# A change to a kernel

A Trainium2 kernel in raw Bass. Each change is traced through the code before it is run; then its result is given, and at the end why.

## The inputs

From the reference program:

~~~python
kernel_name = 'mk_gps_d2_gnn_r8_6b84e8'
~~~

The reference program's inputs, by name, type and shape:

~~~text
x: float32 [1250, 768]
src: int32 [20000]
dst: int32 [20000]
L0_gnn_W: float32 [64, 64]
L0_gnn_attn_l: float32 [1, 12, 64]
L0_gnn_attn_r: float32 [1, 12, 64]
L0_gnn_W_res: float32 [64, 64]
L0_mix_w_qkv: float32 [768, 2304]
L0_mix_w_proj: float32 [768, 768]
L0_mix_b_proj: float32 [768]
L0_ffn_router_w: float32 [8, 768]
L0_ffn_router_b: float32 [8]
L0_ffn_expert_w: float32 [8, 768, 768]
L0_ffn_expert_b: float32 [8, 768]
L1_gnn_W1: float32 [768, 768]
L1_gnn_b1: float32 [768]
L1_gnn_W2: float32 [768, 768]
L1_gnn_b2: float32 [768]
L1_mix_w_qkv: float32 [768, 2304]
L1_mix_w_proj: float32 [768, 768]
L1_mix_b_proj: float32 [768]
L1_ffn_Wg: float32 [8, 768]
L1_ffn_bg: float32 [8]
L1_ffn_W1: float32 [8, 768, 384]
L1_ffn_b1: float32 [8, 384]
L1_ffn_W2: float32 [8, 384, 768]
L1_ffn_b2: float32 [8, 768]
~~~

## The kernel

This version passes the check below. Parts that the changes do not touch are left out, as marked.

~~~python
import concourse.bass as bass
from concourse import mybir
F32 = mybir.dt.float32
FR = mybir.dt.float32r
BF16 = mybir.dt.bfloat16
F16 = mybir.dt.float16
I32 = mybir.dt.int32
U32 = mybir.dt.uint32
ALU = mybir.AluOpType
ACT = mybir.ActivationFunctionType
AX = mybir.AxisListType
P = 128
N = 1250
NT, T = 10, 125
C = 768
KC = C // P
# ... lines 17 to 23 left out
NE = 8
# ... lines 25 to 39 left out
ROUND_P = float(3 << 29)
SLOTS = 6
TURNS = -(-ET // SLOTS)
ETP = TURNS * SLOTS
WSLOTS = 6
DEN_AT = {3: (1, 3), 7: (5, 7), 9: (9,)}
RSLOTS = 3
DCH = [(0, 4), (4, 4), (8, 2)]
# ... lines 48 to 54 stand in the diff
class Jobs:
    def __init__(self):
        self.owner, self.at = [], {}
    def add(self, name, owners):
        self.at[name] = len(self.owner)
        self.owner += owners
    def filled(self, m):
        return sum(o is not None for o in self.owner[:m + 1])
    def emptied(self, who, m):
        return sum(o == who for o in self.owner[:m + 1])
def plan_jobs():
# ... lines 66 to 90 left out
    for L in (1, 2, 3):
# ... lines 92 to 97 left out
        else:
# ... lines 99 to 102 left out
                for t in (2 * c + 2, 2 * c + 3):
                    if t < NT:
                        j.add(f"lnt2_{t}", [a] * 2)
                j.add(f"q1b_{c}", [a] * 3)
            j.add("k1", [a] * 18)
            j.add("v1", [v] * 18)
            j.add("dinv", [v] * 3)
            j.add("proj1", [v] * 20)
# ... lines 111 to 123 stand in the diff
    J = plan_jobs()
    cursor = [(nc.sbuf_base + 63) // 32 * 32]
    def sb(name, shape, dt=F32):
        n = 1
        for s in shape[1:]:
            n *= s
        n *= 2 if dt in (BF16, F16) else 4
        t = nc.alloc_sbuf_tensor_at(name, shape, dt, offset=cursor[0])
        cursor[0] += (n + 31) // 32 * 32
        return t[:]
    PS = nc.alloc_psum_tensor("PS", [P, 8, 512], F32)[:]
    X = sb("X", [T, NT, C])
    xt_base = cursor[0]
    XT = sb("XT", [P, KC, N])
    at_base = cursor[0]
    AT = sb("AT", [T, NT, N], FR)
    ident = sb("ident", [P, P])
# ... lines 141 to 150 left out
    pref = sb("pref", [T, NE])
    pcol = sb("pcol", [P, 1])
    k128 = sb("k128", [T, 32])
    tq = sb("tq", [T, NT])
    io128 = sb("io128", [T, P], BF16)
    before = sb("before", [T, T], BF16)
    onesb = sb("onesb", [T, T], BF16)
    runs = sb("runs", [T, NE, NT])
# ... lines 159 to 165 stand in the diff
    base = cursor[0]
    top = nc.sbuf_usable_end // 32 * 32
    cursor[0] = top - XNB * C * 4
    XN = sb("XN", [T, XNB, C])
    cursor[0] = top - XNB * C * 4
    ARW = sb("ARW", [AR, N])
    cursor[0] = top - XNB * C * 4
    pref_i = sb("pref_i", [T, NE], I32)
# ... lines 174 to 177 left out
    cursor[0] = top - XNB * C * 4 - 8192
# ... lines 179 to 189 left out
    cursor[0] = base
# ... lines 191 to 196 left out
    cursor[0] = small
    QT = sb("QT", [P, KC, N])
    cursor[0] = at_base
# ... lines 200 to 205 left out
    cursor[0] = base
    RBS1 = sb("RB_1", [T, 2, DMAX])
    cursor[0] = base
    iota_i = sb("iota_i", [P, N], I32)
    iota = sb("iota", [P, N], F16)
    OHA = sb("OHA", [T, SLOTS // 2, N], BF16)
    OHD = sb("OHD", [T, SLOTS, T], BF16)
    zeros = sb("zeros", [T, P], BF16)
    AROW = sb("AROW", [T, 2, N])
    cursor[0] = rb_base = base + 5024 + 4 * 2 * DMAX * 4 + 2 * DMAX * 4 + 4 * P * 4 + 64
    RBS = [sb("RB_0", [T, 2, DMAX])]
# ... lines 217 to 222 stand in the diff
    assert cursor[0] <= ut_base + 4 * DMAX * 4
    OHS = [OHA[:, k] for k in range(SLOTS // 2)] + [OHB[:, k] for k in range(SLOTS // 2)]
    cursor[0] = top - XNB * C * 4 - 8192 - 3904
    WBD = sb("WBD", [P, 2 * P])
    gidx = sb("gidx", [80, 2, NT])
    gidx_i = sb("gidx_i", [80, 2, NT], I32)
    tidx = sb("tidx", [80, 2])
# ... lines 230 to 237 left out
    cursor[0] = base + 5024
# ... lines 239 to 243 left out
    cursor[0] = top - XNB * C * 4 - 8192
# ... lines 245 to 247 left out
    cursor[0] = small
    RS = sb("RS", [T, 10, NT, NE])
    R1 = sb("R1", [T, 8, NT])
    SEL = sb("SEL", [T, NE, NT], BF16)
    SUMS = sb("SUMS", [T, NE, NT], BF16)
    CG = sb("CG", [T, NE, NT])
    EB4 = sb("EB4", [T, 4, NE])
    POS = sb("POS", [T, NT, 2])
# ... lines 256 to 261 stand in the diff
    DROW = sb("DROW", [1, N])
    TOK = sb("TOK", [P, ETC])
    XE = sb("XE", [1, ETC, NE])
    XT1 = sb("XT1", [1, 4, ETC])
    TAB = sb("TAB", [1, 3, ETC], I32)
    IDXF = sb("IDXF", [P, 2])
    IDX = sb("IDX", [P, 2], U32)
    EBB1 = sb("EBB1", [P, NE, C])
    assert cursor[0] <= top - XNB * C * 4
    cursor[0] = xt_base
# ... lines 272 to 275 left out
    cursor[0] = at_base
# ... lines 277 to 281 left out
    cursor[0] = small
# ... lines 283 to 288 left out
    cursor[0] = yg_base
    BB1 = sb("BB1", [T, 2, C])
    assert cursor[0] <= top - XNB * C * 4
    cursor[0] = top - XNB * C * 4 - YB[3] * C * 4
# ... lines 293 to 295 left out
    cursor[0] = gt_base
    SQQ = sb("SQQ", [P, 2, KC, len(QC)])
    SQK = sb("SQK", [P, 2, KC, 3])
    S4 = sb("S4", [P, 4, KC])
    SC = sb("SC", [P, 6, KC])
    assert cursor[0] <= gt_base + NT * 2 * H * 4
    EBB = {1: EBB1, 3: EBB3}
    cursor[0] = base + KC * C * 4
    HH = sb("HH", [T, 2, NT, C], FR)
# ... lines 305 to 310 stand in the diff
    cursor[0] = hf_base
    DG = sb("DG", [T, NT, T])
    assert cursor[0] <= top - XNB * C * 4
    cursor[0] = top - 5024
    DB = sb("DB", [P, N])
    sem = nc.alloc_semaphore
    x_in = [sem(f"x_in{g}") for g in range(len(XGROUPS))]
    e_in, gw_in, c_in = sem("e_in"), sem("gw_in"), sem("c_in")
    w_in = [sem("w_in0"), sem("w_in1")]
    consts = sem("consts")
    pe_filled, act_emptied, dve_emptied = sem("pe_filled"), sem("act_emptied"), sem("dve_emptied")
    ln_var, ln_std, xn_ready = sem("ln_var"), sem("ln_std"), sem("xn_ready")
    wide_ready, edge_f, ranged, table_ready = sem("wide_ready"), sem("edge_f"), sem("ranged"), sem("table_ready")
    oh_ready, oh_free, acc_done, arow_ready, tr_filled, tr_emptied = (sem(s) for s in (
        "oh_ready", "oh_free", "acc_done", "arow_ready", "tr_filled", "tr_emptied"))
    vz_ready, gmax_ready, arw_ready, r_exp, r_out, f_ready = (sem(s) for s in (
        "vz_ready", "gmax_ready", "arw_ready", "r_exp", "r_out", "f_ready"))
    wbd_ready, wbd_zero, iota_done = sem("wbd_ready"), sem("wbd_zero"), sem("iota_done")
    w_ready, w_left, acc_full, ut_ready, fin_pe, rdn_ready, n1_ready, fin_dve, pool_step = (sem(s) for s in (
        "w_ready", "w_left", "acc_full", "ut_ready", "fin_pe", "rdn_ready", "n1_ready", "fin_dve", "pool_step"))
    rb_in = [sem(f"rb_in{b}") for b in range(RSLOTS)]
    kexp, qexp, kvb_zero = sem("kexp"), sem("qexp"), sem("kvb_zero")
    gexp_in, gexp_out, gates_ready = sem("gexp_in"), sem("gexp_out"), sem("gates_ready")
    w_used, sum_step = sem("w_used"), sem("sum_step")
# ... lines 335 to 342 stand in the diff
    misc_in = sem("misc_in")
    y_cleared = sem("y_cleared")
    stage_done = sem("stage_done")
    xn_out = [sem(f"xn_out{b}") for b in range(XNB)]
    sel_ready, ranked, tab_ready, y_all = sem("sel_ready"), sem("ranked"), sem("tab_ready"), sem("y_all")
    eb_in = sem("eb_in")
    yg_in = {L: [sem(f"yg_in{L}{b}") for b in range(YB[L])] for L in (1, 3)}
    xg_in, turned_n, xgt_ready, y_filled, y_free, ys_out, yg_used, hid_filled, hid_summed, hid_ready, ht_filled, \
        ht_ready = ({L: [sem(f"{n}{L}{b}") for b in range(2)] for L in (1, 3)} for n in (
# ... lines 352 to 357 left out
    def bank(m):
        return PS[:, m % 8, :]
# ... lines 360 to 382 left out
    last = lambda name, n: J.at[name] + n - 1
# ... lines 384 to 387 left out
    def _(sp):
# ... lines 389 to 408 left out
        def unit_left(u):
            sp.wait_ge(pe_filled, J.filled(used[u]))
# ... lines 411 to 433 left out
        for n, (w, b) in enumerate(((rwT, rb), (fgT, fbg))):
            sp.dma_start(RWS[:, n], w.rearrange("(k p) e -> p k e", p=P)).then_inc(small_in, 16)
            sp.dma_start(RBI[:, n], b.partition_broadcast(T)).then_inc(small_in, 16)
# ... lines 437 to 449 left out
        sp.wait_ge(fin_dve, len(UNITS))
# ... lines 451 to 454 left out
        sp.wait_ge(pe_filled, J.filled(J.at["q1a_0"]))
# ... lines 456 to 479 left out
    def _(pool):
        nc.gpsimd.memset(ident, 0.0).then_inc(pool_step, 1)
        pool.wait_ge(pool_step, 1)
        nc.gpsimd.affine_select(out=ident, in_=ident, compare_op=ALU.not_equal, fill=1.0, base=0,
# ... lines 484 to 491 left out
        pool.wait_ge(pe_filled, J.filled(J.at[f"proj0_{NT - 1}"] + 1))
        nc.gpsimd.iota(iota_i, pattern=[[1, N]], base=0, channel_multiplier=0).then_inc(consts, 1)
        pool.wait_ge(w_ready, 2 * NT * len(UNITS))
        for t in range(NT):
            d = AT[:, t, t * T:(t + 1) * T]
            nc.gpsimd.tensor_tensor(d, d.bitcast(F32), ident[0:T, 0:T], ALU.add).then_inc(loops, 1)
# ... lines 498 to 538 left out
    def _(pe):
        def begin(m):
            for k in range(m - 8, -1, -1):
                if k % 8 == m % 8 and J.owner[k]:
                    pe.wait_ge(act_emptied if J.owner[k] == "act" else dve_emptied, J.emptied(J.owner[k], k))
                    break
            return bank(m)
        def transpose_tile(L, t, m):
            pe.wait_ge(xn_ready, L * NT + t + 1)
            for b in range(2):
                ps = begin(m + b)
                for k in range(3):
                    last = nc.tensor.transpose(ps[:, k * T:(k + 1) * T],
                                               XN[:, t % XNB, (3 * b + k) * P:(3 * b + k + 1) * P], ident[0:T, 0:T])
                last.then_inc(pe_filled, 1)
# ... lines 554 to 556 left out
        def rows(m0, lhsT, w, t, halves=2, last_inc=None):
            for b in range(halves):
                ps = begin(m0 + b)
# ... lines 560 to 562 left out
                last.then_inc(pe_filled, 1)
        def columns(m0, w, rhs):
            for q in range(KC):
                for c, (o, n) in enumerate(CH):
                    ps = begin(m0 + 3 * q + c)
# ... lines 568 to 570 left out
                    last.then_inc(pe_filled, 1)
        pe.wait_ge(consts, 1)
        transpose_tile(0, 0, J.at["lnt0_0"])
        for t in range(NT):
            if t + 1 < NT:
                transpose_tile(0, t + 1, J.at[f"lnt0_{t + 1}"])
            pe.wait_ge(act_emptied, J.emptied("act", J.at[f"lnt0_{t}"] + 1))
            m = J.at[f"kv{t}"]
            rows(m, XT, weights(0), t)
            rows(m + 2, XT, weights(1), t)
            if t == 0:
                pe.wait_ge(edge_f, 1)
                ps = begin(J.at["edges"])
                for k in range(4):
                    last = nc.tensor.transpose(ps[0:T, k * 80:(k + 1) * 80], EF[:, k, :], ident[0:80, 0:80])
                last.then_inc(pe_filled, 1)
            if t == 1:
                pe.wait_ge(ranged, 1)
                ps = begin(J.at["spans"])
                for k in range(2):
                    last = nc.tensor.transpose(ps[0:2 * NT, k * 80:(k + 1) * 80],
                                               hit[:, k, :, :].rearrange("p a b -> p (a b)"), ident[0:80, 0:80])
                last.then_inc(pe_filled, 1)
            if t == 2:
                pe.wait_ge(ranged, 2)
                ps = begin(J.at["rng"])
                nc.tensor.transpose(ps[0:1, 0:2 * NT], rng, ident[0:2 * NT, 0:2 * NT]).then_inc(pe_filled, 1)
                pe.wait_ge(gw_in, 48)
                ps = begin(J.at["attn_vec"])
                nc.tensor.matmul(ps[:, 0:2 * H], wide, attn_sb, start=True, stop=True).then_inc(pe_filled, 1)
        pe.wait_ge(vz_ready, 1)
        for b in range(2):
            ps = begin(J.at["att_rows"] + b)
            for k in range(KC):
                for c in range(2):
                    o, n = RCH[2 * b + c]
                    last = nc.tensor.matmul(ps[c * D:c * D + AR, 0:n], vz[:, k, :], XT[:, k, o:o + n], start=(k == 0),
                                            stop=(k == KC - 1), tile_position=(0, c * D))
            last.then_inc(pe_filled, 1)
        pe.wait_ge(dve_emptied, J.emptied("dve", J.at["kvsum"] - 1))
        pe.wait_ge(act_emptied, J.emptied("act", J.at["kvsum"] - 1))
        for p in range(NP):
            ps = begin(J.at["kvsum"] + p)
            for t in range(NT):
                for h in range(2):
                    o = p * P + h * D
                    last = nc.tensor.matmul(ps[h * D:(h + 1) * D, 0:D + 1], KR[:, t, o:o + D], VR[:, t, p, h, :],
                                            start=(t == 0), stop=(t == NT - 1), tile_position=(0, h * D))
            last.then_inc(pe_filled, 1)
        pe.wait_ge(gmax_ready, 1)
        ps = begin(J.at["att_max"])
        nc.tensor.matmul(ps[:, 0:1], sel44, gmax[:, 4:5], start=True, stop=True).then_inc(pe_filled, 1)
        w = weights(2)
        for q in range(KC):
            for c, (o, n) in enumerate(CH):
                ps = begin(J.at[f"q0_{q}"] + c)
                for k in range(KC):
                    last = nc.tensor.matmul(ps[:, 0:n], w[:, k, q * P:(q + 1) * P], XT[:, k, o:o + n],
                                            start=(k == 0), stop=(k == KC - 1))
                last.then_inc(pe_filled, 1)
            if q == 1:
                pe.wait_ge(arw_ready, 1)
                ps = begin(J.at["att_cols"])
                for k in range(NT):
                    last = nc.tensor.transpose(ps[0:T, k * H:(k + 1) * H], ARW[0:H, k * T:(k + 1) * T], ident[0:H, 0:H])
                last.then_inc(pe_filled, 1)
        pe.wait_ge(dve_emptied, J.emptied("dve", J.at[f"q0_{KC - 1}"] + 2))
        def linear(t):
            for b in range(2):
                ps = begin(J.at[f"lin{t}"] + b)
# ... lines 641 to 643 left out
                last.then_inc(pe_filled, 1)
        def turned_rows(t):
            for b in range(2):
                ps = begin(J.at[f"lint{t}"] + b)
                pe.wait_ge(lo_ready, 2 * t + b + 1)
                for k in range(3):
                    last = nc.tensor.transpose(ps[:, k * T:(k + 1) * T], LO[:, t % 3, (3 * b + k) * P:(3 * b + k + 1) * P],
                                               ident[0:T, 0:T])
                last.then_inc(pe_filled, 1)
        def projected(t):
            pe.wait_ge(act_emptied, J.emptied("act", J.at[f"lint{t}"] + 1))
# ... lines 655 to 668 left out
        pe.wait_ge(act_emptied, J.emptied("act", m))
        pe.wait_ge(dve_emptied, J.emptied("dve", m))
        pe.wait_ge(wbd_ready, 64)
        def turn_round(r):
# ... lines 673 to 675 left out
            ps = PS[0:T, 6 + r % 2, :]
            if kind == "ft":
                for k in range(3):
                    last = nc.tensor.matmul(ps[:, k * P:(k + 1) * P], XT[:, 3 * q + k, g * T:(g + 1) * T], WBD[:, 0:P],
                                            start=True, stop=True)
            else:
                if q == 0:
                    pe.wait_ge(arow_ready, 3 * (g + 1))
                for k in range(4 * q, min(4 * q + 4, NT)):
                    last = nc.tensor.transpose(ps[:, (k % 4) * T:(k % 4 + 1) * T], AROW[:, g % 2, k * T:(k + 1) * T],
                                               ident[0:T, 0:T])
            last.then_inc(tr_filled, 1)
        round_of = {key: r for r, key in enumerate(TRR)}
        for g in range(NT):
            n = nc.tensor.value_load(table[0:1, 1, g:g + 1], min_val=2, max_val=TURNS)
            done_before = nc.tensor.value_load(table[0:1, 2, g:g + 1], min_val=0, max_val=TURNS * NT)
            def counted(u, first):
                for k in range(SLOTS):
                    pe.wait_ge(oh_ready, u * (2 * SLOTS) + 2 * k + 2)
                    for c, (o, w) in enumerate(CH):
                        last = nc.tensor.matmul(PS[0:T, 3 * (g % 2) + c, 0:w], OHD[:, k, :], OHS[k][:, o:o + w],
# ... lines 697 to 705 left out
            nc.tensor.matmul(PS[0:T, 3 * (g % 2) + 2, 0:16], zeros[:, 0:T], zeros[:, 0:16], start=False, stop=True,
# ... lines 707 to 714 left out
        def turned_unit(u):
            c, p = UNITS[u]
            t0, nt = DCH[c]
            if u:
                pe.wait_ge(fin_dve, u)
            for i in range(nt):
                t = t0 + i
                nc.tensor.matmul(PS[0:T, 6, i * P:(i + 1) * P], XT[:, p, t * T:(t + 1) * T], WBD[:, P:], start=True, stop=True)
            pe.wait_ge(ut_ready, 2 * u + 2)
            for i in range(nt):
                nc.tensor.matmul(PS[0:T, 5, 2 * i:2 * i + 2], UT[:, u % 2, 1, i * T:(i + 1) * T], pick, start=True, stop=True)
            for i in range(nt):
                last = nc.tensor.transpose(PS[0:T, 4, i * P:(i + 1) * P], UT[:, u % 2, 0, i * T:(i + 1) * T], ident)
            last.then_inc(fin_pe, 1)
        pe.wait_ge(small_in, 64)
        def turned_half(t, b):
# ... lines 731 to 737 stand in the diff
            for k in range(3):
# ... lines 739 to 753 stand in the diff
                k = u * NT + s
                num, den = PS[:, 2 * (u % 2), 0:n], PS[:, 2 * (u % 2) + 1, 0:n]
                if s == 0 and u >= 2:
                    pe.wait_ge(ut_ready, 2 * (u - 2) + 1)
                pe.wait_ge(w_ready, 2 * k + 2)
                for j in range(2):
                    last = nc.tensor.matmul(num[j * D:(j + 1) * D], F[:, s, 2 * p + j, 0:D], WR[k % WSLOTS][:, j, 0:n],
                                            start=(s == 0), stop=(s == NT - 1), tile_position=(0, j * D))
                if s == NT - 1:
                    last.then_inc(acc_full, 1)
                if s == 3 and u >= 2:
                    pe.wait_ge(ut_ready, 2 * (u - 2) + 2)
                for s1 in DEN_AT.get(s, ()):
                    for q in range(4):
                        s2, j = s1 - 1 + q // 2, q % 2
                        last = nc.tensor.matmul(den[32 * q:32 * (q + 1)], F[:, s2, 2 * p + j, DW - 32:DW],
                                                WR[(u * NT + s2) % WSLOTS][:, j, 0:n], start=(s1 == 1), stop=(s1 == NT - 1),
# ... lines 771 to 787 stand in the diff
        def route(L):
            k = 1 if L == 1 else 2
            pe.wait_ge(sel_ready, k)
            ps = begin(J.at[f"rank{L}"])
            n = NT * NE
            nc.tensor.matmul(ps[0:T, 0:n], before, SEL.rearrange("p e t -> p (e t)"), start=True, stop=False)
            nc.tensor.matmul(ps[0:T, 0:n], onesb, SUMS.rearrange("p e t -> p (e t)"), start=False, stop=True)
            nc.tensor.matmul(ps[0:T, n:n + NE], onesb, SUMS[:, :, NT - 1], start=True, stop=True).then_inc(pe_filled, 1)
            ps = begin(J.at[f"tokens{L}"])
# ... lines 797 to 801 left out
            last.then_inc(pe_filled, 1)
            m = J.at[f"tokens{L}"]
            pe.wait_ge(act_emptied, J.emptied("act", m))
            pe.wait_ge(dve_emptied, J.emptied("dve", m))
        def turn(L, n, a, wait_in, copied=None):
# ... lines 807 to 815 left out
            for k in range(KC):
                last = nc.tensor.transpose(PS[:, b0 + k // 3, (k % 3) * P:(k % 3 + 1) * P], XG[:, a, k * P:(k + 1) * P], ident)
# ... lines 818 to 828 left out
        def expert0(n, a, free=None):
# ... lines 830 to 832 left out
            for b in range(2):
                for k in range(KC):
                    last = nc.tensor.matmul(PS[:, 4 + 2 * a + b, 0:HC], XGT[:, a, k, :],
# ... lines 836 to 853 left out
        for c, (o, n) in enumerate(CH):
            ps = begin(J.at["deg_rows"] + c)
            for t in range(NT):
                last = nc.tensor.matmul(ps[:, 0:n], onesr[0:T, :], AT[:, t, o:o + n], start=(t == 0), stop=(t == NT - 1))
            last.then_inc(pe_filled, 1)
        ps = begin(J.at["deg_cols"])
# ... lines 860 to 862 left out
        last.then_inc(pe_filled, 1)
# ... lines 864 to 866 left out
        for c, (o, n) in enumerate(QC):
            pe.wait_ge(act_emptied, J.emptied("act", J.at[f"lnt2_{2 * c + 1}"] + 1))
            for q in range(KC):
# ... lines 870 to 872 left out
                ps = begin(J.at[f"q1a_{c}"] + q if q < 3 else J.at[f"q1b_{c}"] + q - 3)
                for k in range(KC):
                    last = nc.tensor.matmul(ps[:, 0:n], w[:, k, q * P:(q + 1) * P], XT[:, k, o:o + n],
                                            start=(k == 0), stop=(k == KC - 1))
                last.then_inc(pe_filled, 1)
        for n, name in ((1, "k1"), (2, "v1")):
            columns(J.at[name], weights(U_MIX1 + n), XT)
        pe.wait_ge(dg_ready, 1)
        for q in range(3):
            ps = begin(J.at["dinv"] + q)
            for t in range(4 * q, min(4 * q + 4, NT)):
                last = nc.tensor.matmul(ps[:, (t % 4) * T:(t % 4 + 1) * T], ones[0:T, :], DG[:, t, :], start=True, stop=True)
            last.then_inc(pe_filled, 1)
        w = weights(U_MIX1 + 3)
        pe.wait_ge(dve_emptied, J.emptied("dve", J.at["v1"] + 17))
# ... lines 888 to 890 left out
        for t in range(NT):
            rows(J.at["conv1"] + 2 * t, XT, w, t)
        pe.wait_ge(hf_hi, 20)
        pe.wait_ge(hf_used, 20)
        for q in range(KC):
            for c, (o, n) in enumerate(CH):
                ps = begin(J.at["agg1"] + 3 * q + c)
                for s in range(NT):
                    for v in range(2):
                        last = nc.tensor.matmul(ps[:, 0:n], HH[:, v, s, q * P:(q + 1) * P], AT[:, s, o:o + n],
                                                start=(s + v == 0), stop=(s == NT - 1 and v == 1))
                last.then_inc(pe_filled, 1)
        w = weights(U_GCN + 1)
        pe.wait_ge(h1_ready, 18)
# ... lines 905 to 911 stand in the diff
                    for s in range(NT):
                        for v in range(2):
                            last = nc.tensor.matmul(ps[0:T, 0:HC], AT[:, s, t * T:(t + 1) * T],
                                                    HH[:, v, s, b * HC:(b + 1) * HC],
                                                    start=(s + v == 0), stop=(s == NT - 1 and v == 1))
# ... lines 917 to 926 stand in the diff
        over3 = nc.tensor.value_load(TAB[0:1, 2, 1:2], min_val=1, max_val=2)
        FC = FH // P
        def hidden(n, a, copied=None, free=None):
            slot = weights_of(3, n, U_FF)
            pe.wait_ge(xgt_ready[3], n + 2 if copied is None else copied)
            if not isinstance(n, int):
                pe.wait_ge(hid_summed[3], n if free is None else free)
            for k in range(KC):
                last = nc.tensor.matmul(PS[:, 2 + a, 0:FH], XGT[:, a, k, :],
# ... lines 936 to 938 left out
        def turn_hidden(n, a):
            pe.wait_ge(hid_ready[3], n + 1)
            pe.wait_ge(ht_ready[3], n + 1)
            for k in range(FC):
                last = nc.tensor.transpose(PS[:, 4, k * P:(k + 1) * P], HR[:, a, k * P:(k + 1) * P], ident)
            last.then_inc(ht_filled[3], 1)
        def expert1(n, a):
# ... lines 946 to 949 left out
            for b in range(2):
                for k in range(FC):
                    o = KC * FH + k * C + b * HC
                    last = nc.tensor.matmul(PS[:, 5 + b, 0:HC], HT[:, k, :],
# ... lines 954 to 975 left out
    def _(act):
        def full(m):
            act.wait_ge(pe_filled, J.filled(m))
            return bank(m)
# ... lines 980 to 982 left out
        def turned_tile(L, t):
            for b in range(2):
                ps = full(J.at[f"lnt{L}_{t}"] + b)
                nc.scalar.activation(XT[:, 3 * b:3 * b + 3, t * T:(t + 1) * T],
                                     ps[:, 0:3 * T].rearrange("p (k n) -> p k n", k=3), ACT.Copy).then_inc(act_emptied, 1)
# ... lines 988 to 995 left out
        for t in range(NT):
# ... lines 997 to 1000 left out
            for b in range(2):
                n = 2 * t + b
                ps = full(J.at[f"kv{t}"] + b)
                if n >= 2:
                    act.wait_ge(dve_emptied, J.emptied("dve", J.at[f"kv{t - 1}"] + b))
                lower_exp(TK[:, n % 2, :], ps[0:T, 0:HC], kexp)
            for b in range(2):
                ps = full(J.at[f"kv{t}"] + 2 + b)
                nc.scalar.activation(VR[:, t, 3 * b:3 * b + 3, :, 0:D].rearrange("p k r n -> p (k r) n"),
                                     ps[0:T, 0:HC].rearrange("p (k n) -> p k n", k=6), ACT.Copy).then_inc(act_emptied, 1)
        for r in range(18):
            n = CH[r % 3][1]
            if r == 6:
                ps = full(J.at["att_cols"])[0:T, 0:NT * H]
                nc.scalar.activation(U.rearrange("p t h -> p (t h)"), ps, ACT.Exp, scale=1.0 - SLOPE)
                nc.scalar.activation(P2.rearrange("p t h -> p (t h)"), ps, ACT.Exp, scale=SLOPE)
                nc.scalar.drain().then_inc(act_emptied, 1)
# ... lines 1018 to 1022 left out
            ps = full(J.at[f"q0_{r // 3}"] + r % 3)
            if r >= 4:
                act.wait_ge(dve_emptied, J.emptied("dve", J.at[f"q0_{(r - 4) // 3}"] + (r - 4) % 3))
            else:
                act.wait_ge(pe_filled, J.filled(J.at["kvsum"] + 5))
            lower_exp(TQ[:, r % 4 // 2, r % 2, 0:n], ps[:, 0:n], qexp)
        for t in range(NT):
            for b in range(2):
                ps = full(J.at[f"lint{t}"] + b)
                nc.scalar.activation(QT[:, 3 * b:3 * b + 3, t * T:(t + 1) * T],
                                     ps[:, 0:3 * T].rearrange("p (k n) -> p k n", k=3), ACT.Copy).then_inc(act_emptied, 1)
        def empty_round(r):
            kind, g, q = TRR[r]
            act.wait_ge(tr_filled, r + 1)
            ps = PS[0:T, 6 + r % 2, :]
            if kind == "ft":
                for k in range(6):
                    h = 6 * q + k
                    nc.scalar.activation(F[:, g, h, 0:D], ps[:, k * D:(k + 1) * D], ACT.Copy, scale=P2[:, g, h:h + 1])
                nc.scalar.drain().then_inc(tr_emptied, 1)
            else:
                w = min(4 * q + 4, NT) - 4 * q
                nc.scalar.activation(AT[:, 4 * q:4 * q + w, g * T:(g + 1) * T],
                                     ps[:, 0:w * T].rearrange("p (s n) -> p s n", s=w), ACT.Copy).then_inc(tr_emptied, 1)
        round_of = {key: r for r, key in enumerate(TRR)}
        act.wait_ge(iota_done, 1)
        nc.scalar.activation(F[:, :, :, D:D + 1], P2.unsqueeze(3), ACT.Copy).then_inc(f_ready, 1)
        for g in range(NT):
# ... lines 1051 to 1055 left out
            for c, (o, n) in enumerate(CH):
                nc.scalar.activation(AROW[:, g % 2, o:o + n], PS[0:T, 3 * (g % 2) + c, 0:n], ACT.Copy).then_inc(arow_ready, 1)
# ... lines 1058 to 1061 left out
            empty_round(round_of["at", NT - 1, q])
        def keep_rows(L, t):
            b = t % XNB
            act.wait_ge(xn_ready, L * NT + t + 1)
            act.dma_start(xn_d[t * T:t * T + PA, :], XN[0:PA, b, :]).then_inc(xn_out[b], 16)
            act.dma_start(xn_d[t * T + PA:(t + 1) * T, :], XN[PA:T, b, :]).then_inc(xn_out[b], 16)
        def empty_half(t, b):
            act.wait_ge(tn_filled, 2 * t + b + 1)
# ... lines 1070 to 1075 stand in the diff
                act.wait_ge(acc_full, 2 * u + j + 1)
                if u >= 2 and j == 0:
                    act.wait_ge(fin_pe, u - 1)
                nc.scalar.activation(UT[:, u % 2, j, 0:nt * T], PS[:, 2 * (u % 2) + j, 0:nt * T],
# ... lines 1080 to 1085 stand in the diff
            for j in range(2):
                for i in range(nt):
                    nc.scalar.activation(N1[:, i, j * D:(j + 1) * D], PS[0:T, 4, i * P + j * D:i * P + (j + 1) * D], ACT.Copy,
                                         scale=RDN[:, i, j:j + 1])
            nc.scalar.drain().then_inc(n1_ready, 1)
            if u + 1 in LN1_IN:
                keep_rows(1, LN1_IN[u + 1])
                for b in range(2):
                    empty_half(LN1_IN[u + 1], b)
        for t in range(LATE, NT):
            root(1, t)
        for t in range(LATE, NT):
# ... lines 1098 to 1103 stand in the diff
            act.wait_ge(gates_ready, k)
            nc.scalar.activation(TV[:, :, 1, :], OT, ACT.Copy, scale=pcol[0:T, :]).then_inc(tv_ready, 1)
        def columns_of(L, n, a, turned=None, used=None):
            act.wait_ge(turned_n[L], n + 2 if turned is None else turned)
            b0 = 2 * a if L == 1 else 0
            if not isinstance(n, int):
                act.wait_ge(y_filled[L] if L == 1 else hid_filled[L], n if used is None else used)
            for b in range(2):
                nc.scalar.activation(XGT[:, a, 3 * b:3 * b + 3, :], PS[:, b0 + b, 0:3 * P].rearrange("p (k n) -> p k n", k=3),
                                     ACT.Copy)
# ... lines 1114 to 1136 left out
        def q1_column(c, q):
            o, n = QC[c]
            ps = full(J.at[f"q1a_{c}"] + q if q < 3 else J.at[f"q1b_{c}"] + q - 3)
            nc.scalar.activation(QK[:, q, o:o + n], ps[:, 0:n], ACT.Copy, accum_out=SQQ[:, 0, q, c:c + 1])
            nc.scalar.activation(JK[:, q % 2, 0:n], ps[:, 0:n], ACT.Square, accum_out=SQQ[:, 1, q, c:c + 1])
            nc.scalar.drain().then_inc(act_emptied, 1)
        for c, (o, n) in enumerate(CH):
            ps = full(J.at["deg_rows"] + c)
            nc.scalar.activation(DROW[:, o:o + n], ps[0:1, 0:n], ACT.Copy).then_inc(deg_sum, 1)
            nc.scalar.drain().then_inc(act_emptied, 1)
        ps = full(J.at["deg_cols"])
        nc.scalar.activation(DT, ps[0:T, 0:2 * NT:2], ACT.Sqrt).then_inc(deg_root, 1)
        nc.scalar.drain().then_inc(act_emptied, 1)
# ... lines 1150 to 1163 left out
        for r in range(18):
            q, c = r // 3, r % 3
            o, n = CH[c]
            ps = full(J.at["k1"] + r)
# ... lines 1168 to 1170 left out
            nc.scalar.activation(JK[:, r % 2, 0:n], ps[:, 0:n], ACT.Copy, accum_out=SQK[:, 0, q, c:c + 1])
            nc.scalar.drain().then_inc(act_emptied, 1)
        act.wait_ge(norm_in, 1)
        nc.scalar.activation(SC[:, 0:2], S4[:, 2:4], ACT.Sqrt).then_inc(norm_out, 1)
        def scaled_rows(name, k):
            for r in range(20):
                t, b = r // 2, r % 2
                ps = full(J.at[name] + r)
                if 20 * k + r >= 2:
                    act.wait_ge(hf_used, 20 * k + r - 1)
                nc.scalar.activation(HF[:, b, :], ps[0:T, 0:HC], ACT.Copy, scale=DT[:, t:t + 1]).then_inc(act_emptied, 1)
                nc.scalar.drain()
                nc.scalar.activation(HH[:, 0, t, b * HC:(b + 1) * HC], HF[:, b, :], ACT.Copy).then_inc(hf_hi, 1)
        scaled_rows("conv1", 0)
        act.wait_ge(misc_in, 16)
        for r in range(18):
            q, c = r // 3, r % 3
            o, n = CH[c]
            act.wait_ge(dve_emptied, J.emptied("dve", J.at["agg1"] + r))
            nc.scalar.activation(XT[:, q, o:o + n], TA[:, r % 2, 0:n], ACT.Relu, bias=B1C[:, q:q + 1]).then_inc(h1_ready, 1)
        scaled_rows("conv2", 1)
        root(3, 0)
        for t in range(NT + 1):
            if t + 1 < NT:
                root(3, t + 1)
# ... lines 1196 to 1201 stand in the diff
        over3 = nc.scalar.value_load(TAB[0:1, 2, 1:2], min_val=1, max_val=2)
        nc.scalar.drain().then_inc(y_free[3], 1)
        nc.scalar.drain().then_inc(xgt_ready[3], 1)
        nc.scalar.drain().then_inc(ht_ready[3], 1)
        for b in range(2):
            nc.scalar.drain().then_inc(ys_out[3][b], 16)
        def gelu(n, a):
            act.wait_ge(hid_summed[3], n + 2)
            nc.scalar.activation(HR[:, a, :], HR[:, a, :], ACT.Gelu).then_inc(hid_ready[3], 1)
        def hidden_columns(n):
            act.wait_ge(ht_filled[3], n + 2)
            act.wait_ge(y_filled[3], n + 1)
            nc.scalar.activation(HT, PS[:, 4, 0:FH].rearrange("p (k n) -> p k n", k=FH // P), ACT.Copy).then_inc(ht_ready[3], 1)
# ... lines 1215 to 1227 left out
            store(3, n, 0)
            columns_of(3, n + 1, 0, turned=n + 4, used=n + 2)
            gelu(n + 1, 0)
    @block.vector
    def _(dve):
        def full(m):
            dve.wait_ge(pe_filled, J.filled(m))
# ... lines 1235 to 1240 stand in the diff
        dve.wait_ge(consts, 8)
        V.tensor_copy(pref, pref_i)
        V.tensor_copy(pcol, pcol_i)
        V.tensor_copy(k128, k128_i)
        V.tensor_copy(tq, tq_i)
        V.tensor_copy(io128, io128_i)
        V.tensor_copy(gidx, gidx_i)
        V.tensor_copy(tidx, tidx_i)
        V.drain()
        V.tensor_scalar(before, io128[:, 0:T], pcol[0:T, :], None, ALU.is_gt)
        V.drain()
        V.tensor_scalar(before, before, -1.0, None, ALU.add)
        V.tensor_copy(onesb, ones[0:T, 0:T])
        V.memset(runs[:, :, 1:], 1.0)
        V.memset(runs[:, :, 0:1], 0.0)
        for n in range(2):
# ... lines 1257 to 1262 stand in the diff
        V.memset(KVB, 0.0)
        def half_stats(t, b):
            V.bn_stats(stats[:, t, 6 * b:6 * b + 6], X[:, t, b * HC:(b + 1) * HC])
        def spread_of(L, t):
            for b in range(2):
                half_stats(t, b)
            V.drain()
# ... lines 1270 to 1272 left out
        def normal(L, t):
# ... lines 1274 to 1276 left out
            if t >= XNB:
                if L == 1:
                    dve.wait_ge(tn_filled, 2 * (t - XNB) + 2)
                else:
                    dve.wait_ge(pe_filled, J.filled(J.at[f"lnt{L}_{t - XNB}"] + 1))
# ... lines 1282 to 1294 left out
        for t in range(NT):
# ... lines 1296 to 1302 left out
            if t == 1:
                ps = full(J.at["edges"])
# ... lines 1305 to 1326 left out
            if t == 2:
                ps = full(J.at["spans"])
# ... lines 1329 to 1331 left out
            if t == 3:
                ps = full(J.at["rng"])
# ... lines 1334 to 1357 left out
                ps = full(J.at["attn_vec"])
# ... lines 1359 to 1368 left out
            for b in range(2):
                n = 2 * t + b
                ps = full(J.at[f"kv{t}"] + b)
# ... lines 1372 to 1374 left out
        for b in range(2):
            ps = full(J.at["att_rows"] + b)
# ... lines 1377 to 1383 left out
        for p in range(NP):
            ps = full(J.at["kvsum"] + p)
# ... lines 1386 to 1390 left out
        ps = full(J.at["att_max"])
# ... lines 1392 to 1396 left out
        for r in range(18):
# ... lines 1398 to 1401 left out
            ps = full(J.at[f"q0_{r // 3}"] + r % 3)
# ... lines 1403 to 1406 left out
        def normal_rows(t):
            for b in range(2):
                ps = full(J.at[f"lin{t}"] + b)[0:T, 0:3 * (P + 2)].rearrange("p (k n) -> p k n", k=3)
# ... lines 1410 to 1412 left out
                if b == 0 and t >= 3:
                    dve.wait_ge(pe_filled, J.filled(J.at[f"lint{t - 3}"] + 1))
# ... lines 1415 to 1418 left out
        def add_tile(name, t):
            for b in range(2):
                ps = full(J.at[name] + b)
                xs = X[:, t, b * HC:(b + 1) * HC]
                V.tensor_tensor(xs, ps[0:T, 0:HC], xs, ALU.add).then_inc(dve_emptied, 1)
        def add_rows(name, n=20):
            for r in range(n):
                t, b = r // 2, r % 2
                ps = full(J.at[name] + r)
# ... lines 1428 to 1460 left out
        def denominators(u):
# ... lines 1462 to 1464 left out
            V.tensor_scalar(rdn, PS[0:T, 5, 0:2 * nt], TINY, None, ALU.max)
# ... lines 1466 to 1468 left out
        def add_unit(u):
            c, p = UNITS[u]
            t0, nt = DCH[c]
            dve.wait_ge(n1_ready, u + 1)
            z = N1[:, 0:nt, :]
            V.tensor_tensor(z, z, PS[0:T, 6, 0:nt * P].rearrange("p (t c) -> p t c", t=nt), ALU.add)
            V.drain()
            xs = X[:, t0:t0 + nt, p * P:(p + 1) * P]
            V.scalar_tensor_tensor(out=xs, in0=z, scalar=0.0, in1=xs, op0=ALU.max, op1=ALU.add).then_inc(fin_dve, 1)
# ... lines 1478 to 1484 stand in the diff
            dve.wait_ge(rb_in[u % RSLOTS], 16 * (u // RSLOTS + 1))
            for s in range(NT):
                k = u * NT + s
                if k >= WSLOTS:
                    uu, ss = divmod(k - WSLOTS, NT)
                    if ss >= NT - 2:
                        dve.wait_ge(acc_full, 2 * uu + 2)
# ... lines 1492 to 1498 left out
                if u in LN1_IN and s == 1:
                    V.drain()
                    spread_of(1, LN1_IN[u])
                if u in LN1_IN and s == 3:
                    normal(1, LN1_IN[u])
                if u == len(UNITS) - 1 and s == 1:
                    for t in range(LATE, NT):
# ... lines 1506 to 1512 stand in the diff
        denominators(len(UNITS) - 1)
        add_unit(len(UNITS) - 1)
        V.drain()
        for t in range(LATE, NT):
            half_stats(t, 1)
        V.drain()
        for t in range(LATE, NT):
            V.bn_aggr(mv[:, t, :], stats[:, t, :])
        V.drain()
        for t in range(LATE, NT):
            V.tensor_scalar(std[:, t:t + 1], mv[:, t, 1:2], LN_EPS, None, ALU.add).then_inc(ln_var, 1)
        for t in range(LATE, NT):
            normal(1, t)
        for t in range(LATE, NT):
            bias_logits(t)
        V.drain().then_inc(stage_done, 1)
        def route(L, k, normalised):
# ... lines 1530 to 1538 left out
            left = LG
            for n in range(2):
# ... lines 1541 to 1545 left out
                if n == 0:
                    left = g(7)
                    step(V.scalar_tensor_tensor(out=left, in0=picks[:, 0], scalar=LOWEST, in1=LG, op0=ALU.mult, op1=ALU.add))
# ... lines 1549 to 1552 left out
            V.tensor_tensor(g(0), LG, spread(r(0)), ALU.subtract)
            V.drain().then_inc(gexp_in, 1)
            ps = full(J.at[f"rank{L}"])
# ... lines 1556 to 1578 left out
            ps = full(J.at[f"tokens{L}"])
# ... lines 1580 to 1608 left out
        def expert_rows(L, n, a, i):
# ... lines 1610 to 1613 left out
            V.tensor_tensor(YS[:, a, :].rearrange("p (b c) -> p b c", b=2), PS[:, b0:b0 + 2, 0:HC],
# ... lines 1615 to 1646 left out
        for t in range(NT):
            V.tensor_scalar(DG[:, t, :], ident[0:T, 0:T], DT[:, t:t + 1], None, ALU.mult)
        V.drain().then_inc(dg_ready, 1)
        for r in range(18):
            q, c = r // 3, r % 3
            o, n = CH[c]
            dve.wait_ge(act_emptied, J.emptied("act", J.at["k1"] + r))
# ... lines 1654 to 1662 left out
        V.scalar_tensor_tensor(out=SC[:, 4], in0=SC[:, 2], scalar=float(N), in1=SC[:, 3], op0=ALU.mult, op1=ALU.add)
# ... lines 1664 to 1668 left out
        for r in range(18):
            q, c = r // 3, r % 3
            o, n = CH[c]
            ps = full(J.at["v1"] + r)
            V.scalar_tensor_tensor(out=QK[:, q, o:o + n], in0=ps[:, 0:n], scalar=SC[:, 5, q:q + 1], in1=QK[:, q, o:o + n],
                                   op0=ALU.mult, op1=ALU.mult).then_inc(dve_emptied, 1)
        for q in range(3):
            ps = full(J.at["dinv"] + q)
# ... lines 1677 to 1692 left out
        for r in range(18):
            o, n = CH[r % 3]
            ps = full(J.at["agg1"] + r)
# ... lines 1696 to 1699 left out
        for t in range(NT + 1):
            if t < NT:
                for b in range(2):
                    ps = full(J.at[f"agg2_{t}"] + b)
                    xs = X[:, t, b * HC:(b + 1) * HC]
                    V.scalar_tensor_tensor(out=xs, in0=ps[0:T, 0:HC], scalar=DT[:, t:t + 1], in1=xs, op0=ALU.mult,
                                           op1=ALU.add).then_inc(dve_emptied, 1)
                V.drain()
                if t == NT - 1:
                    V.drain().then_inc(stage_done, 1)
# ... lines 1710 to 1716 stand in the diff
        route(3, 2, False)
        dve.wait_ge(eb_in, 48)
        turns3 = nc.vector.value_load(TAB[0:1, 2, 0:1], min_val=1, max_val=ET_MAX // 2 - 1)
        over3 = nc.vector.value_load(TAB[0:1, 2, 1:2], min_val=1, max_val=2)
        def hidden_bias(n, a, turned=None):
            dve.wait_ge(hid_filled[3], n + 2)
            if not isinstance(n, int):
                dve.wait_ge(ht_filled[3], n if turned is None else turned)
            e = nc.vector.value_load(TAB[0:1, 0, bass.ds(n, 1)], min_val=0, max_val=NE - 1)
            V.tensor_tensor(HR[:, a, :], PS[:, 2 + a, 0:FH], BH[:, bass.ds(e, 1), :].rearrange("p a b -> p (a b)"),
# ... lines 1727 to 1773 left out
~~~

## The check

Each version is built for the chip and then run in the instruction-level simulator with its race detector on. The run must end, and the outputs must be finite and agree with the reference within bounds. A version can fail by a data race, a semaphore race, a deadlock, NaN or inf, wrong values, a read of memory that it has not written, or a refusal by the build. The simulator fills memory that was never written with NaN and refuses most reads of bytes that still belong to an earlier tile. The race detector takes semaphore waits and drains, with what follows from them, as order. Queue order serves between TensorE's matmuls and transposes, except in the row-tile case below; on another engine it does not order a compute instruction's write after an earlier compute instruction's read, whatever the distance. It also counts as data races, when nothing orders them, two engines on one PSUM bank and 32-partition quadrant, reads included; two matmuls from different row tiles of one tiling mode into one bank and quadrant; and two Pool instructions in which different Q7 cores both read or both write the same 16 partitions, the cores being counted from each operand's start partition. A wait on an engine's compute instruction covers its earlier compute instructions. Most reads of SBUF or PSUM bytes last written under another tensor's name are refused, padding included.

## Change 1, to the kernel above

~~~diff
--- before.py
+++ after.py
@@ -48,7 +48,9 @@
 UNITS = [(c, p) for c in range(len(DCH)) for p in range(NP)]
 LATE = DCH[-1][0]
 LN1_IN = {(c + 1) * NP + 1 + i: DCH[c][0] + i for c in range(len(DCH) - 1) for i in range(DCH[c][1])}
-LG_AT = 384
+LR_AT = 384
+LG_AT = 64
+RG = 4
 DMAX = 4 * T
 QC = [(o, 250) for o in range(0, N, 250)]
 YB = {1: 4, 3: 7}
@@ -111,13 +113,15 @@
             j.add("conv1", [a] * 20)
             j.add("agg1", [v] * 18)
             j.add("conv2", [a] * 20)
-            for t in range(NT + 3):
+            for t in range(NT + 4):
                 if t < NT:
                     j.add(f"agg2_{t}", [v] * 2)
                 if 2 <= t < NT + 2:
                     j.add(f"lnt3_{t - 2}", [a] * 2)
-                if t >= 3:
-                    j.add(f"lg3_{t - 3}", [v])
+                if 3 <= t < NT + 3:
+                    j.add(f"lr3_{t - 3}", [a])
+                if t >= 4:
+                    j.add(f"lg3_{t - 4}", [v])
     return j
 def graph_transformer(nc, xn_d, y_d, x, src, dst, gW, gWT, gWresT, attnT, w0, wp0, bp0, rwT, rb, ewT, eb,
                       W1, b1c, W2, b2, w1, wp1, bp1, fgT, fbg, fW1, fb1, fW2, fb2, out):
@@ -159,7 +163,9 @@
     tqk = sb("tqk", [T, KT])
     IDXA = sb("IDXA", [T, KT], U32)
     GW = sb("GW", [T, 2, NT])
-    RWS = sb("RWS", [P, 2, KC, NE])
+    RWA = sb("RWA", [P, 2 * KC * NE + P // RG - NE])
+    RWS = RWA[:, 0:2 * KC * NE].rearrange("p (n k e) -> p n k e", n=2, k=KC)
+    fold = sb("fold", [P, NE])
     RBI = sb("RBI", [T, 2, NE])
     LG = sb("LG", [T, NT, NE])
     DT = sb("DT", [T, NT])
@@ -217,6 +223,7 @@
     F = sb("F", [T, NT, H, DW])
     ut_base = cursor[0]
     UT = sb("UT", [P, 2, 2, DMAX])
+    LR = {1: sb("LR1", [P, 2, T])}
     assert cursor[0] <= top - XNB * C * 4 - 8192 - 4096, cursor[0]
     cursor[0] = ut_base
     OHB = sb("OHB", [T, SLOTS // 2, N], BF16)
@@ -256,6 +263,9 @@
     TB = sb("TB", [T, 2, KT])
     TL = sb("TL", [T, KT])
     OHR = sb("OHR", [T, KT, P], BF16)
+    ot_base = cursor[0]
+    LR[2] = sb("LR2", [P, 2, T])
+    cursor[0] = ot_base
     OT = sb("OT", [T, KT, ETC])
     TV = sb("TV", [T, KT, 2, ETC], BF16)
     TOKF = sb("TOKF", [P, ETC])
@@ -305,6 +315,9 @@
     hf_base = cursor[0]
     assert hf_base >= yg_base + 2 * C * 4
     HF = sb("HF", [T, 2, HC])
+    ta_base = cursor[0]
+    LR[3] = sb("LR3", [P, 2, T])
+    cursor[0] = ta_base
     TA = sb("TA", [P, 2, 418])
     B1C = sb("B1C", [P, KC])
     assert cursor[0] <= top - 5024, cursor[0]
@@ -335,8 +348,8 @@
     k2_ready, k2_used, deg_sum, deg_root, hf_hi, hf_used, h1_ready, loops = (sem(s) for s in (
         "k2_ready", "k2_used", "deg_sum", "deg_root", "hf_hi", "hf_used", "h1_ready", "loops"))
     lo_ready = sem("lo_ready")
-    tn_filled, tn_emptied, lg_filled, lg_emptied, dg_ready = (sem(s) for s in (
-        "tn_filled", "tn_emptied", "lg_filled", "lg_emptied", "dg_ready"))
+    tn_filled, tn_emptied, lr_filled, lr_emptied, lg_filled, lg_emptied, dg_ready = (sem(s) for s in (
+        "tn_filled", "tn_emptied", "lr_filled", "lr_emptied", "lg_filled", "lg_emptied", "dg_ready"))
     norm_in, norm_out = sem("norm_in"), sem("norm_out")
     tok_ready, tv_ready = sem("tok_ready"), sem("tv_ready")
     mix_bias, small_in, done, stored = sem("mix_bias"), sem("small_in"), sem("done"), sem("stored")
@@ -731,7 +744,7 @@
             if b == 0:
                 pe.wait_ge(xn_ready, LN_AT[1] + t + 1)
                 if 0 < t < LATE:
-                    pe.wait_ge(lg_emptied, t)
+                    pe.wait_ge(lr_emptied, t)
             elif t < LATE:
                 pe.wait_ge(tn_emptied, 2 * t + 1)
             ps = PS[:, 7 if t < LATE else 2 * (t - LATE) + b, :]
@@ -739,15 +752,23 @@
                 last = nc.tensor.transpose(ps[:, k * T:(k + 1) * T],
                                            XN[:, t % XNB, (3 * b + k) * P:(3 * b + k + 1) * P], ident[0:T, 0:T])
             last.then_inc(tn_filled, 1)
-        def logits(n, ps, t):
+        def logit_rows(n, ps, t):
             for k in range(KC):
-                last = nc.tensor.matmul(ps, XT[:, k, t * T:(t + 1) * T], RWS[:, n, k, :], start=(k == 0), stop=(k == KC - 1))
+                g = k % RG
+                last = nc.tensor.matmul(ps[g * (P // RG):(g + 1) * (P // RG), :], RWA[:, (n * KC + k) * NE:(n * KC + k) * NE + P // RG],
+                                        XT[:, k, t * T:(t + 1) * T], start=(k < RG), stop=(k + RG >= KC),
+                                        tile_position=(0, g * (P // RG)))
             return last
+        def logit_rows1(t):
+            pe.wait_ge(tn_emptied, 2 * t + 2)
+            if 0 < t <= LATE:
+                pe.wait_ge(lr_emptied, t)
+            ps = PS[:, 6, 0:T] if t > LATE else PS[:, 7, LR_AT:LR_AT + T]
+            logit_rows(0, ps, t).then_inc(lr_filled, 1)
         def logits1(t):
-            pe.wait_ge(tn_emptied, 2 * t + 2)
-            if t:
-                pe.wait_ge(lg_emptied, t)
-            logits(0, PS[0:T, 7, LG_AT + t * NE:LG_AT + (t + 1) * NE], t).then_inc(lg_filled, 1)
+            pe.wait_ge(lr_emptied, t + 1)
+            nc.tensor.matmul(PS[0:T, 4 if t > LATE else 5, LG_AT + t * NE:LG_AT + (t + 1) * NE], LR[1 if t < LATE else 2][:, t % 2, :], fold, start=True,
+                             stop=True).then_inc(lg_filled, 1)
         for u, (c, p) in enumerate(UNITS):
             n = DCH[c][1] * T
             for s in range(NT):
@@ -771,17 +792,22 @@
                                                 tile_position=(0, 32 * q))
                     last.then_inc(acc_full if s1 == NT - 1 else w_left, 1)
                 if s == 3 and u:
+                    if u - 1 in LN1_IN:
+                        pe.wait_ge(fin_dve, u - 1)
+                        logits1(LN1_IN[u - 1])
                     turned_unit(u - 1)
                 if u in LN1_IN:
                     t = LN1_IN[u]
                     if s in (5, 7):
                         turned_half(t, (s - 5) // 2)
                     if s == 9:
-                        logits1(t)
+                        logit_rows1(t)
         turned_unit(len(UNITS) - 1)
         for t in range(LATE, NT):
             for b in range(2):
                 turned_half(t, b)
+        for t in range(LATE, NT):
+            logit_rows1(t)
         for t in range(LATE, NT):
             logits1(t)
         pe.wait_ge(lg_emptied, NT)
@@ -905,7 +931,7 @@
         for t in range(NT):
             rows(J.at["conv2"] + 2 * t, XT, w, t)
         pe.wait_ge(hf_used, 40)
-        for t in range(NT + 3):
+        for t in range(NT + 4):
             if t < NT:
                 for b in range(2):
                     ps = begin(J.at[f"agg2_{t}"] + b)
@@ -917,10 +943,14 @@
                     last.then_inc(pe_filled, 1)
             if 2 <= t < NT + 2:
                 transpose_tile(3, t - 2, J.at[f"lnt3_{t - 2}"])
-            if t >= 3:
+            if 3 <= t < NT + 3:
                 pe.wait_ge(act_emptied, J.emptied("act", J.at[f"lnt3_{t - 3}"] + 1))
-                ps = begin(J.at[f"lg3_{t - 3}"])
-                logits(1, ps[0:T, 0:NE], t - 3).then_inc(pe_filled, 1)
+                ps = begin(J.at[f"lr3_{t - 3}"])
+                logit_rows(1, ps[:, 0:T], t - 3).then_inc(pe_filled, 1)
+            if t >= 4:
+                pe.wait_ge(act_emptied, J.emptied("act", J.at[f"lr3_{t - 4}"]))
+                ps = begin(J.at[f"lg3_{t - 4}"])
+                nc.tensor.matmul(ps[0:T, 0:NE], LR[3][:, t % 2, :], fold, start=True, stop=True).then_inc(pe_filled, 1)
         route(3)
         pe.wait_ge(tab_ready, 2)
         turns3 = nc.tensor.value_load(TAB[0:1, 2, 0:1], min_val=1, max_val=ET_MAX // 2 - 1)
@@ -1070,6 +1100,10 @@
             ps = PS[:, 7 if t < LATE else 2 * (t - LATE) + b, :]
             nc.scalar.activation(XT[:, 3 * b:3 * b + 3, t * T:(t + 1) * T],
                                  ps[:, 0:3 * T].rearrange("p (k n) -> p k n", k=3), ACT.Copy).then_inc(tn_emptied, 1)
+        def empty_rows(t):
+            act.wait_ge(lr_filled, t + 1)
+            ps = PS[:, 6, 0:T] if t > LATE else PS[:, 7, LR_AT:LR_AT + T]
+            nc.scalar.activation(LR[1 if t < LATE else 2][:, t % 2, :], ps, ACT.Copy).then_inc(lr_emptied, 1)
         for u, (c, p) in enumerate(UNITS):
             nt = DCH[c][1]
             for j in range(2):
@@ -1080,6 +1114,11 @@
                                      ACT.Copy).then_inc(ut_ready, 1)
             if u + 1 in LN1_IN:
                 root(1, LN1_IN[u + 1])
+            if u in LN1_IN:
+                t = LN1_IN[u]
+                if t >= 2:
+                    act.wait_ge(lg_filled, t - 1)
+                empty_rows(t)
             act.wait_ge(rdn_ready, u + 1)
             if u:
                 act.wait_ge(fin_dve, u)
@@ -1098,6 +1137,9 @@
             keep_rows(1, t)
             for b in range(2):
                 empty_half(t, b)
+        for t in range(LATE, NT):
+            act.wait_ge(lg_filled, t - 1)
+            empty_rows(t)
         def route(k):
             act.wait_ge(gexp_in, k)
             nc.scalar.activation(RS[:, 1], RS[:, 0], ACT.Exp).then_inc(gexp_out, 1)
@@ -1196,6 +1238,9 @@
             if t:
                 keep_rows(3, t - 1)
                 turned_tile(3, t - 1)
+            for n in ([t - 2] if 2 <= t < NT else [NT - 2, NT - 1] if t == NT else []):
+                ps = full(J.at[f"lr3_{n}"])
+                nc.scalar.activation(LR[3][:, n % 2, :], ps[:, 0:T], ACT.Copy).then_inc(act_emptied, 1)
         route(2)
         act.wait_ge(tab_ready, 2)
         turns3 = nc.scalar.value_load(TAB[0:1, 2, 0:1], min_val=1, max_val=ET_MAX // 2 - 1)
@@ -1235,6 +1280,7 @@
             return bank(m)
         V = nc.vector
         V.memset(ones, 1.0)
+        V.memset(RWA, 0.0)
         V.memset(WBD, 0.0).then_inc(wbd_zero, 1)
         V.memset(vz, 0.0)
         V.memset(sel44, 0.0)
@@ -1257,6 +1303,9 @@
             V.tensor_copy(tqk[:, n:KT:2], tq)
         V.tensor_copy(onesr, ones)
         V.tensor_tensor(pick, ident[:, 31:64:32], ident[:, 95:128:32], ALU.add)
+        for g in range(RG):
+            o = g * (P // RG)
+            V.tensor_copy(fold[o:o + P // RG, :], ident[o:o + P // RG, o:o + NE])
         V.tensor_copy(sel44[:, 0:H], ident[0:H, 0:H])
         V.tensor_copy(sel44[:, 32:32 + H], ident[0:H, 0:H])
         V.memset(VR[:, :, :, :, D:], 1.0)
@@ -1478,7 +1527,7 @@
         dve.wait_ge(small_in, 64)
         def bias_logits(t):
             dve.wait_ge(lg_filled, t + 1)
-            V.tensor_tensor(LG[:, t, :], PS[0:T, 7, LG_AT + t * NE:LG_AT + (t + 1) * NE], RBI[:, 0, :],
+            V.tensor_tensor(LG[:, t, :], PS[0:T, 4 if t > LATE else 5, LG_AT + t * NE:LG_AT + (t + 1) * NE], RBI[:, 0, :],
                             ALU.add).then_inc(lg_emptied, 1)
         for u, (c, p) in enumerate(UNITS):
             t0, nt = DCH[c]
@@ -1506,7 +1555,7 @@
                         half_stats(t, 0)
                 if u and s == 6:
                     denominators(u - 1)
-                if u - 1 in LN1_IN and s == 4:
+                if u - 1 in LN1_IN and s == 8:
                     bias_logits(LN1_IN[u - 1])
                 if u and s == 9:
                     add_unit(u - 1)
@@ -1710,7 +1759,7 @@
                 spread_of(3, t)
             if t:
                 normal(3, t - 1)
-            for n in ([t - 3] if 3 <= t < NT else list(range(NT - 3, NT)) if t == NT else []):
+            for n in ([t - 4] if 4 <= t < NT else list(range(NT - 4, NT)) if t == NT else []):
                 ps = full(J.at[f"lg3_{n}"])
                 V.tensor_tensor(LG[:, n, :], ps[0:T, 0:NE], RBI[:, 1, :], ALU.add).then_inc(dve_emptied, 1)
         V.drain()
~~~

### Trace

1. The hunks in order:
- Constants: `LR_AT`=384, `LG_AT`=64, `RG`=4.
- Job plan: one more step, with ACT-owned `lr3_*` ahead of DVE-owned `lg3_*`.
- `RWA` (120 floats) holds `RWS` as a view; `fold` [128,8] is new.
- `LR1` follows `UT`, `LR2` lies on `OT`, `LR3` on `TA`.
- New semaphores `lr_filled`, `lr_emptied`.
- `turned_half` waits on `lr_emptied`.
- `logit_rows`, `logit_rows1`, `logits1`: four column tiles, then a fold matmul. Banks 7/6, then 5/4.
- Unit loop: `logits1` at s==3 of the next unit; the late tail is split in two loops.
- Layer 3 PE loop: `lr3`, then `lg3`.
- ACT: `empty_rows` in the units and late, and `lr3` copies.
- DVE: memset of `RWA`, `fold` copies, `bias_logits` moved from bank 7 to 5/4 and from s==4 to s==8, layer 3 lag 4.

2. Arithmetic of the split. k=0..3 start quadrants 0..3; k=4,5 add to quadrants 0,1; stop holds for k=2..5. The Trainium skill's PSUM page says first_mm clears bits per bank and quadrant, so a start in quadrant 1 leaves quadrant 0's sum alone. All tiles are `(0, 32g)`: one row tile. The lhsT slice is 32 columns, and the last begins at (6+5)*8=88 and ends at 120, the width of `RWA`. Its trailing 24 columns hold other weights or zeros, so 24 rows per quadrant are unwanted. `fold[o:o+32] = ident[o:o+32, o:o+8]` has a one only at row o+j, column j, so j=8..31 get weight 0. Finite times zero is harmless. The fold matmul gives [125,8] with K=128, and every row of `LR` is written from 128 PSUM rows. The values agree.

3. `RWA` initialisation. `V.memset(RWA, 0.0)` and the SP DMAs into `RWS` write the same bytes. Does something order them? The memset precedes `V.memset(WBD, 0.0).then_inc(wbd_zero, 1)`, so a wait on that covers it, as does anything after the first `xn_ready`. SP's lines before the DMA (411 to 433) are left out, and they follow the definition of `unit_left`, which waits on `pe_filled`. Nothing printed shows a race, and nothing printed closes it fully. PE reads after `small_in` 64, all four DMAs. `fold` is copied after `consts` 8, from partitions 0/32/64/96: legal starts.

4. Which units matter: NP=6, so `LN1_IN` is 7..10 → t=0..3 and 13..16 → t=4..7; LATE=8. Bank 7 columns: transposes use 0..374, rows 384..508, within 512.

5. Bank 7, t=0 (u=7): s=5 and 7 transpose, s=9 `logit_rows1(0)` after `tn_emptied` 2. ACT iteration 7 reads after `lr_filled` 1. Unit 8, s=5: `turned_half(1,0)` waits `lr_emptied` 1, so ACT has left. Middle, t=4 (u=13): `lr_emptied` 4 was reached in iteration 10. t=7: `logit_rows1` waits `lr_emptied` 7 and `tn_emptied` 16. Every alternation between PE and ACT is covered.

6. Bank 5. In unit 8, PE waits `fin_dve` 7, then `lr_emptied` 1, then writes columns 64..71. Could DVE still read bank 5? `fin_dve` 7 comes from `add_unit(6)` at unit 7 s==9, after `denominators(6)` at s==6. In unit 9 the wait is `fin_dve` 8, from unit 8 s==9, after `bias_logits(0)` at s==8. Unit 12 has no `logits1`; `turned_unit(11)` waits `fin_dve` 11, after `bias_logits(3)` in unit 11. On the DVE side, s==8 follows `denominators`, which reads the pick results that `fin_pe` announces; its wait is left out, but that read existed before. `turned_unit`'s start flags clear bits, not the data at column 64. ACT reads bank 4, not 5, here. The move to s==8 is therefore consistent.

7. Is there a cycle? In unit u, s=3, PE needs ACT iteration u-1 to reach `empty_rows`. That needs `acc_full` 2u (PE, unit u-1 s=9), `lr_filled` (same place), and `root(1, LN1_IN[u])`, fed by DVE at unit u s==1. DVE gets there on WR slots freed by unit u-1 and on `n1_ready` u-1 from ACT iteration u-2. None needs PE unit u s=3. At s=9 `logit_rows1` needs `tn_emptied` 2t+2 from the end of ACT iteration u-1, which needs `rdn_ready` u from DVE s==6 and so PE s=3, and `tn_filled` from PE s=5 and s=7, all before s=9. No cycle appears.

8. `LR1` reuse: ACT writes slot t%2 after `lg_filled` t-1, so `logits1(t-2)` has read it. For t=2 the wait is 1; for t=7 it is 6. t=0,1 are first uses. Bytes are written under `LR1` before being read.

9. Late tail. `logit_rows1(8)`: `tn_emptied` 18, `lr_emptied` 8, bank 7. `logit_rows1(9)`: `tn_emptied` 20, bank 6, last read by DVE in `add_unit(17)`, which precedes `normal(1,t)` and the `xn_ready` PE waited for. ACT waits `lg_filled` 7 and 8; `logits1(7)` ran in unit 17, so both are met before PE needs `lr_emptied` 9 and 10. `logits1(8)` writes bank 5, `logits1(9)` bank 4, so DVE's read for 8 does not meet PE's write for 9. Bank 4's N1 reads by ACT precede `add_unit(17)`. `LR2` on `OT`: WR, F, UT and N1 accesses all precede that `xn_ready` too. Its PE reads precede `stage_done` through `lg_filled`.

10. Layer 3 counts. ACT empties lnt0, lnt1, lr0, lnt2, lr1, ..., lnt9, lr8, lr9; the plan has the same order. DVE empties agg0..agg4, lg0, agg5, lg1, ..., agg9, lg5..lg9; also the plan's. The PE loop orders jobs as the plan does. A middle step t=6: lr3_3 needs lnt3_3 (ACT iteration 4), lg3_2 needs lr3_2 (iteration 4). ACT iteration 6 awaits DVE's spread of tile 7, which needs agg2_7, one PE step on, whose banks last held lr3_2 and lg3_1: emptied already. No cycle.

11. `LR3` slots: lr3_n is at PE step n+3 and lg3_{n-2} at n+2, so `full(lr3_n)` orders the overwrite. `t % 2` equals (t-4)%2. On `TA`: ACT's last `TA` read raises `h1_ready` 18, PE waits for it before conv2, and the `LR3` write waits on later `pe_filled`. DVE's `TA` writes were waited for by ACT. `LR3` is 1000 bytes against 3344, so `B1C` is untouched.

12. Space: persistent growth is 96+32 bytes, plus 1024 for `LR1`; the asserts cannot be totalled from the printed lines.

13. Weighing up: no printed line produces a fault. The riskiest new access is the DVE read of logits in bank 5 beside PE's `turned_unit`, closed by `pe.wait_ge(fin_dve, u - 1)` before `logits1` and the move to s==8. The `RWA` memset against SP's DMA rests on left-out lines. The forecast is a pass.

Verdict before the run: it passes the check (chance of passing: 77 in 100).

### Result

The version passed the check. It also gave the right result on a Trainium2 chip.

## Why change 1 passed

A near version failed with a data race:

~~~text
RaceCondition: Single-core race (core 0)
WRITE(LR3_176) without proper synchronization with prior op READ(XN_78) that updates xn_out0 to 144, but this WRITE only waited on xn_out0 >= 128. The prior op is SDMA packets on HWDGE queue of Activation (qActDynamicHW) engines 0,1,2,3,4,5,6,7,8,9,10,11,12,13,14,15 (#47 on engine 0).
Prior Instruction I-9342 : ACT DMACopy wait:S[xn_ready]>=31 out=[dt.float32@xn_rows_set:[[768, 112], [1, 768]]] in=[dt.float32@XN_78_set:[[2304, 112], [1, 768]]] queue=qActDynamicHW mode=Copy oob_is_err=True cce_op=AluOpType.bypass single_packet=False ant_dge_precooked=True  update:S[xn_out0]+=16
[cut]
~~~

From that version to this one:

~~~diff
--- before.py
+++ after.py
@@ -316,7 +316,9 @@
     assert hf_base >= yg_base + 2 * C * 4
     HF = sb("HF", [T, 2, HC])
+    ta_base = cursor[0]
+    LR[3] = sb("LR3", [P, 2, T])
+    cursor[0] = ta_base
     TA = sb("TA", [P, 2, 418])
     B1C = sb("B1C", [P, KC])
-    LR[3] = sb("LR3", [P, 2, T])
     assert cursor[0] <= top - 5024, cursor[0]
     cursor[0] = hf_base
~~~

The easiest place to break was the address of `LR[3]`. Its write is ACT's copy of `lr3_n`, while the DMAs of `keep_rows(3, ...)` may still be reading `XN`.

This version saves `ta_base = cursor[0]` before `LR[3]` and sets `cursor[0] = ta_base` after it, so the buffer shares the bytes of `TA`. `HF` takes 3072 bytes, so `LR[3]` ends, padded, at hf_base+4096. `DG` starts at hf_base, takes 5024, and its assert keeps it below `top - XNB * C * 4`, the start of `XN`. So `LR[3]` lies below `XN`. The old uses of those bytes are closed too: `TA` is finished once `h1_ready` reaches 18, before conv2.

The near version put `LR[3]` after `B1C`, at hf_base+6464 to +7488, bound only by `top - 5024`; `XN` begins 9216 bytes below `top`. The message pairs that write with the tile-0 read of `XN` slot 0: 128 from four layer-1 tiles, plus 16. The writer had waited only for 128; it is likely the copy of `lr3_1`. The deciding rule comes from the message: an engine's write over bytes that a DMA still reads needs proper synchronization with that DMA, as by a wait on the semaphore it updates.

The trace in hindsight. The forecast was right. Step 11 came nearest: it checked `LR[3]` against `TA` and `B1C`, but did not ask whether it reached `XN`, where the near version failed; the `DG` assert answers that. Step 12 set the space sums aside, and step 13 ranked bank 5 as riskiest. Steps 3 and 6 rested in part on left-out lines (SP's order before the weight DMA, the wait in `denominators`). The run settles, for the simulator, the `RWA` memset against the DMA, the unit-loop waits and the space asserts; the chip run gave the right values.

To carry over. When a change lays a new buffer over reused SBUF, compute its byte range against every buffer whose DMA reads may still be in flight, as `XN` here, not only against the buffers named beside it.
